# A change to a kernel

A Trainium2 kernel in Tile for eight cores. Each change is traced through the code before it is run; then its result is given, and at the end why.

## The inputs

The reference program's inputs, by name, type and shape, before any split over the cores:

~~~text
x: bfloat16 [128, 64, 128]
ctx_1024: bfloat16 [128, 64, 128]
L0_attn_Wq: bfloat16 [128, 1024]
L0_attn_bq: bfloat16 [1024]
L0_attn_Wk: bfloat16 [128, 1024]
L0_attn_bk: bfloat16 [1024]
L0_attn_Wv: bfloat16 [128, 1024]
L0_attn_bv: bfloat16 [1024]
L0_attn_Wproj: bfloat16 [1024, 128]
L0_attn_bproj: bfloat16 [128]
L0_attn_wq_feat: bfloat16 [64, 32]
L0_attn_wk_feat: bfloat16 [64, 32]
L0_xattn_Wq: bfloat16 [128, 128]
L0_xattn_bq: bfloat16 [128]
L0_xattn_Wk: bfloat16 [128, 128]
L0_xattn_bk: bfloat16 [128]
L0_xattn_Wv: bfloat16 [128, 128]
L0_xattn_bv: bfloat16 [128]
L0_xattn_Wo: bfloat16 [128, 128]
L0_xattn_bo: bfloat16 [128]
L0_ffn_W_fc: bfloat16 [512, 128]
L0_ffn_ln_w: bfloat16 [512]
L0_ffn_ln_b: bfloat16 [512]
L0_ffn_W_proj: bfloat16 [128, 512]
~~~

## The kernel

This version passes the check below.

~~~python
from functools import cache
import ml_dtypes
import numpy as np
from concourse import mybir
from concourse.libnrt import (PhysicalAddress, get_dma_mask_from_physical, logical_to_physical_core_id)
F32 = mybir.dt.float32
BF = mybir.dt.bfloat16
ACT = mybir.ActivationFunctionType
ALU = mybir.AluOpType
AX = mybir.AxisListType
_C = ("core_a", "core_b", "hbm")
def input_shard_spec():
    return {"x": (_C, None, None), "ctx_1024": (_C, None, None)}
@cache
def _routes():
    res = []
    for par in (0, 1):
        phys = [logical_to_physical_core_id(lg, par, trn_type="TRN2") for lg in range(128)]
        m = {}
        for lg, ph in enumerate(phys):
            c = lg - lg % 8
            tot = sum(bin(get_dma_mask_from_physical(phys[c + r], phys[c])).count("1") for r in range(1, 8))
            m[ph] = (lg % 8, PhysicalAddress.from_phys(phys[c]), get_dma_mask_from_physical(ph, phys[c]), tot)
        res.append(m)
    return res
def _tables():
    p = np.arange(128)
    cols = {}
    cols["idn"] = np.eye(128)
    cols["cen"] = np.eye(128) - 1.0 / 128
    cols["par2"] = (p[:, None] // 64 == np.arange(2)[None])
    cols["jh"] = (p[:, None] // 8 % 4 == np.arange(4)[None])
    cols["jm"] = -1.0 * (p[:, None] % 4 == np.arange(4)[None])
    cols["tm"] = -1e-6 * (p[:, None] // 16 == np.arange(4)[None])
    cols["mh"] = -0.5 * np.ones((128, 4))
    g = np.arange(16)
    cols["hm"] = ((np.arange(4)[:, None] == g[None] // 4)[None] & (p[:, None, None] // 32 == g[None, None] % 4)).reshape(128, 64)
    c = np.arange(8)
    cols["vm"] = (g[None, None] == (2 * c[None, :] + p[:, None] // 64)[:, :, None]).reshape(128, 128)
    cols["hb"] = (p[:, None] // 8 == g[None])
    cols["hh"] = (p[:, None] // 8 == p[None] // 8)
    cols["sel"] = (p[:, None, None] % 32 == (2 * np.arange(2)[:, None] + np.arange(128)[None] // 64)[None]).reshape(128, 256)
    off, o = {}, 0
    for k, v in cols.items():
        off[k] = (o, o + v.shape[1])
        o += v.shape[1]
    tab = np.concatenate([v.astype(np.float32) for v in cols.values()], axis=1).astype(ml_dtypes.bfloat16)
    return tab, off
def kernel(tc, ins, outs):
    nc = tc.nc
    out = outs[0]
    NOSYNC = mybir.DependencyInfo(mybir.DependencyClass.NoSync, mybir.DependencyReason.DATA)
    V, S, P, T = nc.vector, nc.scalar, nc.gpsimd, nc.tensor
    from contextlib import ExitStack
    with ExitStack() as st:
        cst = st.enter_context(tc.sbuf_pool(name="cst", bufs=1))
        big = st.enter_context(tc.sbuf_pool(name="big", bufs=1))
        hp = st.enter_context(tc.sbuf_pool(name="hp", bufs=2))
        up = st.enter_context(tc.sbuf_pool(name="up", bufs=4))
        psp = [st.enter_context(tc.psum_pool(name=f"psp{i}", bufs=n)) for i, n in enumerate((3, 3, 2))]
        cur = [0]
        chain = {}
        def ps(shape=(128, 512), dt=F32, pool=None):
            return psp[cur[0] if pool is None else pool].tile(list(shape), dt, tag="ps", name="ps")
        def dep(a, b):
            tc.add_manual_dep(a, b.name, NOSYNC, reason="order")
        def mm(key, o, l, r, start=True, stop=True, chk=False):
            i = T.matmul(o, lhsT=l, rhs=r, start=start, stop=stop, skip_group_check=chk)
            i = i.ins
            if key is not None:
                k = id(key)
                if k in chain:
                    dep(i, chain[k][1])
                chain[k] = (key, i)
            return i
        def tr(o, i, idn):
            return T.transpose(o, i, idn)
        blk = tc.block(name="main", schedule_with_timeline_sim=True)
        blk.__enter__()
        S.preload_act_table_set("natural_log_exp_and_others")
        xin = ins["x"][:, :, :].rearrange("b s d -> (b s) d")
        cin = ins["ctx_1024"][:, :, :].rearrange("b s d -> (b s) d")
        x_nat = big.tile([128, 8, 128], BF, name="x_nat")
        c_nat = big.tile([128, 8, 128], BF, name="c_nat")
        wk_n = big.tile([128, 1024], BF, name="wk_n")
        wq_n = big.tile([128, 1024], BF, name="wq_n")
        wv_n = big.tile([128, 1024], BF, name="wv_n")
        wp_n = big.tile([128, 8, 128], BF, name="wp_n")
        rows = cst.tile([64, 128], BF, name="rows")
        rows2 = cst.tile([64, 128], BF, name="rows2")
        wf = cst.tile([128, 2, 32], BF, name="wf")
        xw = big.tile([128, 4, 128], BF, name="xw")
        wfc = big.tile([128, 4, 128], BF, name="wfc")
        wpr = big.tile([128, 512], BF, name="wpr")
        tab_np, off = _tables()
        NT = tab_np.shape[1]
        tab_d = nc.inline_tensor(tab_np, name="tab_d")
        tab = cst.tile([128, NT], BF, name="tab")
        cut = off["hh"][0]
        xv = xin.rearrange("(t p) d -> p t d", p=128)
        R_BQ, R_BK, R_XQ, R_XK, R_BV, R_BP, R_XV, R_XO, R_LW, R_LB, NR = 0, 8, 16, 17, 18, 26, 27, 28, 29, 33, 37
        P.memset(rows[:], 0.0)
        P.memset(rows2[:], 0.0)
        def rowload(eng, nm, r0, n):
            eng.dma_start(out=(rows if r0 < R_BV else rows2)[r0:r0 + n, :], in_=ins[nm][:].rearrange("(r f) -> r f", r=n))
        nc.sync.dma_start(out=wk_n[:], in_=ins["L0_attn_Wk"][:, :])
        nc.scalar.dma_start(out=tab[:, 0:cut], in_=tab_d[:, 0:cut])
        for qi, nm in ((1, "L0_attn_wk_feat"), (0, "L0_attn_wq_feat")):
            for j in range(2):
                P.dma_start(out=wf[64 * j:64 * j + 64, qi, :], in_=ins[nm][:, :])
        nc.sync.dma_start(out=x_nat[:], in_=xv)
        nc.scalar.dma_start(out=wq_n[:], in_=ins["L0_attn_Wq"][:, :])
        nc.sync.dma_start(out=c_nat[:], in_=cin.rearrange("(t p) d -> p t d", p=128))
        rowload(nc.scalar, "L0_attn_bq", R_BQ, 8)
        rowload(nc.scalar, "L0_attn_bk", R_BK, 8)
        for i, nm in enumerate(("L0_xattn_Wq", "L0_xattn_Wk", "L0_xattn_Wv", "L0_xattn_Wo")):
            nc.sync.dma_start(out=xw[:, i, :], in_=ins[nm][:, :])
        rowload(nc.scalar, "L0_xattn_bq", R_XQ, 1)
        rowload(nc.scalar, "L0_xattn_bk", R_XK, 1)
        nc.sync.dma_start(out=tab[:, cut:NT], in_=tab_d[:, cut:NT])
        nc.sync.dma_start(out=wv_n[:], in_=ins["L0_attn_Wv"][:, :])
        nc.sync.dma_start(out=wp_n[:], in_=ins["L0_attn_Wproj"][:, :].rearrange("(c p) d -> p c d", p=128))
        rowload(nc.sync, "L0_attn_bv", R_BV, 8)
        rowload(nc.sync, "L0_attn_bproj", R_BP, 1)
        rowload(nc.sync, "L0_xattn_bv", R_XV, 1)
        rowload(nc.sync, "L0_xattn_bo", R_XO, 1)
        nc.sync.dma_start(out=wfc[:], in_=ins["L0_ffn_W_fc"][:, :].rearrange("(c p) d -> p c d", p=128))
        nc.sync.dma_start(out=wpr[:], in_=ins["L0_ffn_W_proj"][:, :])
        rowload(nc.sync, "L0_ffn_ln_w", R_LW, 4)
        rowload(nc.sync, "L0_ffn_ln_b", R_LB, 4)
        def tb(nm):
            return tab[:, off[nm][0]:off[nm][1]]
        E = cst.tile([64, 4, 4, 128], BF, name="E")
        P.tensor_copy(out=E[:].rearrange("k t g (j f) -> k (t g j) f", f=32),
                      in_=tab[0:64, 0:64].unsqueeze(2).to_broadcast([64, 64, 32]))
        idn, cen, par2 = tb("idn"), tb("cen"), tb("par2")
        hm = tb("hm").rearrange("p (g h) -> p g h", g=4)
        vm, hb, hh = tb("vm").rearrange("p (c h) -> p c h", c=8), tb("hb"), tb("hh")
        sel = tb("sel").rearrange("p (a m) -> p a m", a=2)
        f0, f1 = off["jh"][0], off["mh"][1]
        tabf = cst.tile([128, f1 - f0], F32, name="tabf")
        V.tensor_copy(out=tabf[:], in_=tab[:, f0:f1])
        jh, jm, tm, mhalf = (tabf[:, off[k][0] - f0:off[k][1] - f0] for k in ("jh", "jm", "tm", "mh"))
        EB = cst.tile([128, 4, 128], BF, name="EB")
        P.memset(EB[:], 0.0)
        BO = cst.tile([128, 128], BF, name="BO")
        P.memset(BO[:], 0.0)
        L0 = cst.tile([128, 128], BF, name="L0")
        P.memset(L0[:], 0.0)
        P.memset(L0[0:1, :], 1.0)
        bvbd = big.tile([128, 8, 65], BF, name="bvbd")
        onesc = cst.tile([128, 128], BF, name="onesc")
        P.memset(onesc[:], -1.0)
        ones32 = cst.tile([128, 128], F32, name="ones32")
        P.memset(ones32[:], 1.0)
        RT, mx = [], []
        for H in range(2):
            r_ = cst.tile([128, 128], BF, name=f"RT{H}")
            P.memset(r_[64:128, :], 1.0)
            RT.append(r_)
            m_ = cst.tile([128, 4, 4, 32], BF, name=f"mx{H}")
            P.memset(m_[:], 0.0)
            mx.append(m_)
        vaug = big.tile([128, 16, 8, 9], BF, name="vaug")
        P.memset(vaug[:], 1.0)
        wc = big.tile([128, 4, 130], BF, name="wc")
        P.memset(wc[:], 1.0)
        PARTS = [(0, 0, 4), (1, 0, 2), (1, 2, 2)]
        z3s = {}
        for k, n in (((0, 0), 4), ((1, 0), 2), ((1, 2), 2)):
            z3s[k] = big.tile([128, n, 129], F32, name=f"z3_{k[0]}{k[1]}")
            P.memset(z3s[k][:, :, 128:129], 128e-5 ** 0.5)
        epsc = cst.tile([128, 1], F32, name="epsc")
        P.memset(epsc[:], 1e-5)
        every = [big.tile([128, 7, 128 * n], BF, name=f"every{i}") for i, (_, _, n) in enumerate(PARTS)]
        dni, ksi, rti, lnx, x1Ti = [], [], [], [], []
        late, lastpow = [None], [None]
        def evac(o, i, on):
            i = (S.copy if on == "S" else V.tensor_copy)(out=o, in_=i)
            if on == "V":
                late[0] = i.ins
        def trans8(src_of, n=8):
            p = ps((128, n, 128), BF)
            for i in range(n):
                tr(p[:, i, :], src_of(i), idn)
            return p
        xT = big.tile([128, 1024], BF, name="xT")
        wT = {}
        def wtrans(nm, wn):
            p = trans8(lambda i: wn[:, 128 * i:128 * i + 128])
            w = big.tile([128, 8, 128], BF, name="wT" + nm)
            (S.copy if nm == "v" else V.tensor_copy)(out=w[:], in_=p[:])
            wT[nm] = w
        def xtrans(H):
            p = trans8(lambda i: x_nat[:, 4 * H + i, :], 4)
            (V.tensor_copy if H else S.copy)(out=xT[:].rearrange("d (t p) -> d t p", t=8)[:, 4 * H:4 * H + 4], in_=p[:])
        wkf = big.tile([128, 512], BF, name="wkf")
        wqf = big.tile([128, 512], BF, name="wqf")
        def fold(nm, qi, dst):
            for j in range(2):
                p = ps((128, 8, 32))
                sl = slice(64 * j, 64 * j + 64)
                for c in range(8):
                    mm(None, p[:, c, :], wT[nm][sl, c, :], wf[sl, qi, :])
                (V.tensor_copy if j else S.copy)(out=dst[:].rearrange("d (c j f) -> d j c f", c=8, j=2)[:, j], in_=p[:])
        cols = cst.tile([128, 64], F32, name="cols")
        colb = cst.tile([128, 64], BF, name="colb")
        bqk = cst.tile([128, 4], F32, name="bqk")
        bqi = []
        cq = cst.tile([128, 64], BF, name="cq")
        xqk = cst.tile([128, 2], F32, name="xqk")
        def rowcols():
            p = ps((128, 64), BF)
            tr(p[:], rows[:], idn[0:64, 0:64])
            V.tensor_copy(out=xqk[:], in_=p[:, R_XQ:R_XK + 1])
            V.tensor_copy(out=cq[:], in_=p[:])
        def qkbias():
            p = ps()
            for c in range(8):
                for j in range(2):
                    i = 2 * (c % 2) + j
                    sl = slice(64 * j, 64 * j + 64)
                    o = p[32 * i:32 * i + 32, c // 2:c // 2 + 1]
                    mm(p, o, wf[sl, 0, :], cq[sl, R_BQ + c:R_BQ + c + 1], True, False)
                    mm(p, o, wf[sl, 1, :], cq[sl, R_BK + c:R_BK + c + 1], False, True)
            bqi.append(V.tensor_copy(out=bqk[:], in_=p[:, 0:4]).ins)
        def smallcols():
            p = ps((128, 64), BF)
            tr(p[:], rows2[:], idn[0:64, 0:64])
            V.tensor_copy(out=cols[:], in_=p[:])
            V.tensor_copy(out=colb[:], in_=p[:])
        Mh = big.tile([128, 16, 128], BF, name="Mh")
        bvi = []
        def mprep():
            wpm = cst.tile([128, 8], F32, name="wpm")
            dep(V.tensor_reduce(out=wpm[:], in_=wp_n[:], axis=AX.X, op=ALU.add).ins, dni[0])
            P.tensor_scalar(out=wpm[:], in0=wpm[:], scalar1=1.0 / 128, scalar2=None, op0=ALU.mult)
            wp_c = big.tile([128, 8, 128], BF, name="wp_c")
            bvi.append(P.tensor_tensor(out=wp_c[:], in0=wp_n[:], in1=wpm[:].unsqueeze(2).to_broadcast([128, 8, 128]),
                                          op=ALU.subtract).ins)
            return wp_c
        def mprep2(wp_c):
            for j in range(2):
                for hf in range(2):
                    p = ps((128, 4, 128))
                    for i in range(4):
                        c = 4 * hf + i
                        mm(None, p[:, i, :], wT["v"][64 * j:64 * j + 64, c, :], wp_c[64 * j:64 * j + 64, c, :])
                    dst = Mh[:].rearrange("d (c j) o -> d j c o", j=2)[:, j, 4 * hf:4 * hf + 4, :]
                    (V.tensor_copy if hf else S.copy)(out=dst, in_=p[:])
        def bprep(wp_c):
            P.tensor_tensor(out=bvbd[:, :, 0:64].rearrange("p c (t h) -> p c t h", t=4),
                            in0=colb[:, R_BV:R_BV + 8].unsqueeze(2).unsqueeze(3).to_broadcast([128, 8, 4, 16]),
                            in1=vm.unsqueeze(2).to_broadcast([128, 8, 4, 16]), op=ALU.mult)
            P.tensor_copy(out=bvbd[:, :, 64], in_=colb[:, R_BV:R_BV + 8])
            p = ps()
            for c in range(8):
                mm(p, p[0:65, 0:128], bvbd[:, c, :], wp_c[:, c, :], c == 0, c == 7, True)
            mm(p, p[64:65, 0:128], colb[:, R_BP:R_BP + 1], cen, False, True, True)
            V.tensor_tensor(out=EB[0:64], in0=p[0:64, 0:128].unsqueeze(1).to_broadcast([64, 4, 128]),
                            in1=tm[0:64].unsqueeze(2).to_broadcast([64, 4, 128]), op=ALU.mult)
            S.copy(out=EB[64:65], in_=p[64:65, 0:128].unsqueeze(1).to_broadcast([1, 4, 128]))
        xwT = big.tile([128, 4, 128], BF, name="xwT")
        cT = big.tile([128, 1024], BF, name="cT")
        KT = big.tile([128, 16, 64], BF, name="KT")
        Kbd = big.tile([128, 16, 4, 64], BF, name="Kbd")
        WQ, WK, WV, WO = range(4)
        bq_s = cst.tile([128, 1], F32, name="bq_s")
        sm = 8.0 ** -0.5
        def xprep():
            p = trans8(lambda i: xw[:, i, :], 3)
            V.tensor_copy(out=xwT[:, 0:3, :], in_=p[:])
        def xprep_o():
            p = ps()
            mm(None, p[:, 0:128], xw[:, WO, :], cen)
            V.tensor_copy(out=xwT[:, WO, :], in_=p[:, 0:128])
        def cprep():
            p = trans8(lambda i: c_nat[:, i, :])
            V.tensor_copy(out=cT[:].rearrange("d (t p) -> d t p", t=8), in_=p[:])
        def kproj():
            for hf in range(2):
                p = ps()
                mm(None, p[:], xwT[:, WK, :], cT[:, 512 * hf:512 * hf + 512])
                S.activation(out=KT[:, 8 * hf:8 * hf + 8, :].rearrange("p b k -> p (b k)"), in_=p[:], func=ACT.Identity,
                             bias=xqk[:, 1:2], scale=1.0)
        flag = cst.tile([1, 1], mybir.dt.int32, name="flag")
        qb = cst.tile([1, 1], F32, name="qb")
        def gram():
            p = ps()
            mm(None, p[:, 0:128], xwT[:, WQ, :], xwT[:, WQ, :])
            gm = cst.tile([128, 128], F32, name="gm")
            st2 = cst.tile([128, 2], F32, name="st2")
            V.tensor_tensor(out=gm[:], in0=p[:, 0:128], in1=hh, op=ALU.mult)
            V.tensor_reduce(out=st2[:, 0:1], in_=gm[:], axis=AX.X, op=ALU.add, apply_absolute_value=True)
            V.tensor_tensor(out=st2[:, 1:2], in0=xqk[:, 0:1], in1=xqk[:, 0:1], op=ALU.mult)
            st2b = cst.tile([128, 2], BF, name="st2b")
            V.tensor_scalar(out=st2b[:], in0=st2[:], scalar1=1.01, scalar2=None, op0=ALU.mult)
            return st2b
        def gram2(st2b):
            p = ps((128, 2, 128))
            for i in range(2):
                mm(None, p[0:1, i, :], st2b[:, i:i + 1], idn)
            m2 = cst.tile([1, 2], F32, name="mq2")
            V.tensor_reduce(out=m2[:], in_=p[0:1], axis=AX.X, op=ALU.max)
            V.tensor_scalar(out=qb[:], in0=m2[:, 0:1], scalar1=143.0 / 88.0, scalar2=m2[:, 1:2], op0=ALU.mult, op1=ALU.add)
        def scorebound():
            ksq = cst.tile([128, 1024], BF, name="ksq")
            kt = KT[:].rearrange("p b k -> p (b k)")
            for hf in range(2):
                sl = slice(512 * hf, 512 * hf + 512)
                ki = V.tensor_tensor(out=ksq[:, sl], in0=kt[:, sl], in1=kt[:, sl], op=ALU.mult)
            dep(ksi[0], ki.ins)
            p = ps((128, 8, 16))
            for t in range(8):
                mm(None, p[:, t, :], ksq[:, 128 * t:128 * t + 128], hb)
            st1 = cst.tile([128, 1], F32, name="st1")
            st1b = cst.tile([128, 1], BF, name="st1b")
            V.tensor_reduce(out=st1[:], in_=p[:].rearrange("p t h -> p (t h)"), axis=AX.X, op=ALU.max)
            V.tensor_scalar(out=st1b[:], in0=st1[:], scalar1=1.01, scalar2=None, op0=ALU.mult)
            return st1b
        def scorebound2(st1b):
            p = ps()
            mm(None, p[0:1, 0:128], st1b[:], idn)
            m1 = cst.tile([1, 1], F32, name="mk1")
            V.tensor_reduce(out=m1[:], in_=p[0:1, 0:128], axis=AX.X, op=ALU.max)
            (V.tensor_scalar(out=flag[:], in0=m1[:], scalar1=qb[:], scalar2=4900.0 / 11.0, op0=ALU.mult,
                                       op1=ALU.is_le).ins)
        def kbd(hf):
            if hf == 0:
                P.tensor_scalar(out=bq_s[:], in0=xqk[:, 0:1], scalar1=sm, scalar2=None, op0=ALU.mult)
            for j in range(4):
                P.tensor_scalar(out=Kbd[:, 8 * hf:8 * hf + 8, j, :], in0=KT[:, 8 * hf:8 * hf + 8, :],
                                scalar1=jh[:, j:j + 1], scalar2=None, op0=ALU.mult)
        def xprep_b():
            p = ps()
            mm(p, p[0:1, 0:128], colb[:, R_XO:R_XO + 1], cen, True, False)
            mm(p, p[0:1, 0:128], colb[:, R_XV:R_XV + 1], xwT[:, WO, :], False, True)
            V.tensor_copy(out=BO[0:1, :], in_=p[0:1, 0:128])
        def xprep2():
            for hf in range(2):
                p = ps((128, 8, 8, 8))
                for i in range(8):
                    b = 8 * hf + i
                    for jj in range(2):
                        mm(None, p[64 * jj:64 * jj + 64, i], cT[:, 64 * b:64 * b + 64],
                           xwT[:, WV, :].rearrange("c (g j d) -> c j g d", g=8, j=2)[:, jj])
                dep(S.copy(out=vaug[:, 8 * hf:8 * hf + 8, :, 0:8], in_=p[:]).ins, lnx[-1])
        cb = cst.tile([128, 128], F32, name="cb")
        hmn = cst.tile([128, 128], F32, name="hmn")
        def fprep():
            asum = cst.tile([128, 2], F32, name="asum")
            for i, w in ((0, wfc[:].rearrange("p c d -> p (c d)")), (1, wpr[:])):
                ja = up.tile([128, 512], BF, name="ja")
                dep(S.activation(out=ja[:], in_=w, func=ACT.Abs, accum_out=asum[:, i:i + 1]).ins, rti[-1])
            return asum
        def fprep1(asum):
            p = ps()
            mm(None, p[:, 0:2], ones32[:], asum[:])
            thr = cst.tile([128, 2], F32, name="thr")
            nth = cst.tile([128, 2], F32, name="nth")
            V.tensor_scalar(out=thr[:], in0=p[:, 0:2], scalar1=0.5 / 65536, scalar2=0.5e-6, op0=ALU.mult, op1=ALU.add)
            V.tensor_scalar(out=nth[:], in0=thr[:], scalar1=-1.0, scalar2=None, op0=ALU.mult)
            return thr, nth
        def fprep1b(tn):
            thr, nth = tn
            tern = []
            for i, w in ((0, wfc[:].rearrange("p c d -> p (c d)")), (1, wpr[:])):
                a = cst.tile([128, 512], BF, name=f"ta{i}")
                b = cst.tile([128, 512], BF, name=f"tb{i}")
                q = cst.tile([128, 512], BF, name=f"tq{i}")
                dep(V.tensor_scalar(out=a[:], in0=w, scalar1=thr[:, i:i + 1], scalar2=None, op0=ALU.is_gt).ins, late[0])
                dep(V.tensor_scalar(out=b[:], in0=w, scalar1=nth[:, i:i + 1], scalar2=None, op0=ALU.is_lt).ins, late[0])
                P.tensor_tensor(out=q[:], in0=a[:], in1=b[:], op=ALU.subtract)
                tern.append(q)
            return tern
        wfpT = big.tile([128, 8, 128], BF, name="wfpT")
        wfT, wpT = wfpT[:, 0:4, :].rearrange("d c h -> d (c h)"), wfpT[:, 4:8, :]
        wpc = big.tile([128, 4, 128], BF, name="wpc")
        lnbb = cst.tile([128, 4, 128], BF, name="lnbb")
        def fprep2(tern):
            p = trans8(lambda i: tern[i // 4][:, 128 * (i % 4):128 * (i % 4) + 128])
            p2 = ps()
            for c in range(4):
                mm(None, p2[:, c:c + 1], tern[1][:, 128 * c:128 * c + 128], onesc[:, 0:1])
            return p, p2
        def fprep2b(pp, after):
            p, p2 = pp
            dep(V.tensor_copy(out=wfpT[:], in_=p[:]).ins, after)
            wbar = cst.tile([128, 4], F32, name="wbar")
            V.tensor_scalar(out=wbar[:], in0=p2[:, 0:4], scalar1=1.0 / 128, scalar2=None, op0=ALU.mult)
            bc = [128, 4, 128]
            P.tensor_tensor(out=wpc[:], in0=wpT, in1=wbar[:].unsqueeze(2).to_broadcast(bc), op=ALU.add)
            P.tensor_tensor(out=wc[:, :, 0:128], in0=wpc[:], in1=cols[:, R_LW:R_LW + 4].unsqueeze(2).to_broadcast(bc), op=ALU.mult)
            P.tensor_copy(out=lnbb[:], in_=colb[:, R_LB:R_LB + 4].unsqueeze(2).to_broadcast(bc))
        def fprep3():
            p = ps()
            for c in range(4):
                mm(p, p[:, 0:128], onesc[:], wc[:, c, 0:128], c == 0, c == 3)
            V.tensor_copy(out=hmn[:], in_=p[:, 0:128])
            p = ps()
            for c in range(4):
                mm(p, p[:, 0:128], lnbb[:, c, :], wpc[:, c, :], c == 0, c == 3)
            V.tensor_copy(out=cb[:], in_=p[:, 0:128])
        def rsqrt(v, nm, n=4, eps=None):
            y = hp.tile([128, n], F32, name=f"rs_y{nm}{n}")
            if eps is not None:
                P.tensor_scalar(out=v[:], in0=v[:], scalar1=eps, scalar2=None, op0=ALU.add)
            lastpow[0] = P.tensor_tensor(out=y[:], in0=v[:], in1=mhalf[:, 0:n], op=ALU.pow).ins
            return y
        def lnstat(zs, n):
            ss = hp.tile([128, n], F32, name=f"lss{n}")
            for u in range(n):
                junk = up.tile([128, 129], BF, name="lj3")
                if n == 4:
                    V.scalar_tensor_tensor(out=junk[:], in0=zs[:, u, :], scalar=1.0 / 128, in1=zs[:, u, :], op0=ALU.mult,
                                           op1=ALU.mult, accum_out=ss[:, u:u + 1])
                    continue
                S.activation(out=junk[:], in_=zs[:, u, :], func=ACT.Square, scale=128.0 ** -0.5,
                             accum_out=ss[:, u:u + 1])
            return rsqrt(ss, "l", n)
        def lnmul(zs, rs, dst, n=4):
            n = dst.shape[1]
            V.tensor_tensor(out=dst, in0=zs, in1=rs[:].unsqueeze(2).to_broadcast([128, n, 128]), op=ALU.mult)
        def lnorm(zs, dst, act):
            ss = hp.tile([128, 4], F32, name="lsn")
            for u in range(4):
                junk = up.tile([128, 128], BF, name="lj")
                S.activation(out=junk[:], in_=zs[:, u, :], func=ACT.Square, scale=128.0 ** -0.5, accum_out=ss[:, u:u + 1])
            if act:
                rs = hp.tile([128, 4], F32, name="lrs")
                S.activation(out=rs[:], in_=ss[:], func=ACT.Ln, bias=epsc[:], scale=1.0)
                lnx.append(S.activation(out=rs[:], in_=rs[:], func=ACT.Exp, scale=-0.5).ins)
            else:
                rs = rsqrt(ss, "l", 4, 1e-5)
            lnmul(zs[:], rs, dst)
        kp = big.tile([128, 8, 512], BF, name="kp")
        qp = big.tile([128, 4, 1024], BF, name="qp")
        GT = big.tile([128, 16, 16, 32], BF, name="GT")
        CP = big.tile([128, 16, 4, 128], BF, name="CP")
        x1T, x1s, x2s, qns, QTs, KSs, Rs, xcs, x2Ts, x2cs, gTs, FY, Oss = ([None] * 2 for _ in range(13))
        Sps, zos, sqs, ycs = {}, {}, {}, []
        last_exp = [None]
        def attn_k(H, ts=range(4)):
            for tH in ts:
                t = 4 * H + tH
                p = ps()
                mm(None, p[:], xT[:, 128 * t:128 * t + 128], wkf[:])
                ki = S.activation(out=kp[:, t, :], in_=p[:], func=ACT.Exp)
        def attn_q(H, gs=range(4)):
            T0 = 512 * H
            for g in gs:
                p = ps()
                mm(None, p[:], wqf[:, 128 * g:128 * g + 128], xT[:, T0:T0 + 512])
                qi = S.activation(out=qp[:, g, T0:T0 + 512], in_=p[:], func=ACT.Exp, bias=bqk[:, g:g + 1], scale=1.0)
                if H and g == 3:
                    dep(qi.ins, lnx[-1])
        def attn_g(H, on, tHs=range(4)):
            for tH in tHs:
                t = 4 * H + tH
                for par in range(2):
                    p = ps()
                    sl = slice(64 * par, 64 * par + 64)
                    mm(None, p[:], x_nat[sl, t, :], kp[sl, t, :])
                    evac(GT[:, 2 * t + par].rearrange("d h f -> d (h f)"), p[:], on[2 * tH + par])
        def attn_ks(H):
            p = ps((128, 8, 4))
            for tH in range(4):
                for g in range(4):
                    mm(None, p[:, 2 * tH:2 * tH + 2, g], kp[:, 4 * H + tH, 128 * g:128 * g + 128], par2)
            KS = hp.tile([128, 8, 4, 16], BF, name="KS")
            ksi.append(V.tensor_tensor(out=KS[:], in0=p[:].unsqueeze(3).to_broadcast([128, 8, 4, 16]),
                                       in1=hm.unsqueeze(1).to_broadcast([128, 8, 4, 16]), op=ALU.mult).ins)
            KSs[H] = KS
        def attn_d(H):
            T0, KS = 512 * H, KSs[H]
            p = ps((128, 4, 16))
            for b in range(8):
                par = b % 2
                for g in range(4):
                    mm(p, p[64 * par:64 * par + 64, b // 2, :], qp[:, g, T0 + 64 * b:T0 + 64 * b + 64], KS[:, b, g, :],
                       g == 0, g == 3)
            dn = hp.tile([128, 64], F32, name="dn")
            (V.tensor_scalar(out=dn[:], in0=p[:].rearrange("p t h -> p (t h)"), scalar1=1e-6, scalar2=None,
                                       op0=ALU.add).ins)
            R = hp.tile([128, 64], BF, name="R")
            with nc.allow_low_precision(reason="bf16 operand"):
                dni.append(V.reciprocal(out=R[:], in_=dn[:]).ins)
            Rs[H] = R
        def attn_rt(H):
            R = Rs[H]
            p = ps((64, 128), BF)
            tr(p[:], R[:], idn)
            rti.append((V.tensor_copy if H else S.copy)(out=RT[H][0:64, :], in_=p[:]).ins)
        def attn_e(H):
            T0 = 512 * H
            qn = hp.tile([128, 4, 512], BF, name="qn")
            for g in range(4):
                p = ps((128, 4, 128))
                for tH in range(4):
                    mm(None, p[:, tH, :], E[:, tH, g, :], RT[H][0:64, :])
                V.tensor_tensor(out=qn[:, g, :], in0=qp[:, g, T0:T0 + 512], in1=p[:].rearrange("p t k -> p (t k)"),
                                op=ALU.mult)
            qns[H] = qn
        def attn_c(H, on, bs=range(8)):
            for b in bs:
                bb = 8 * H + b
                p = ps((128, 4, 128))
                for g in range(4):
                    for i in range(4):
                        mm(None, p[32 * i:32 * i + 32, g, :], GT[:, bb, 4 * g + i, :], Mh[:, 4 * g + i, :])
                evac(CP[:, bb], p[:], on[b])
        def attn_z1(H):
            zos[H] = z = ps((128, 4, 128))
            for tH in range(4):
                t = 4 * H + tH
                mm(z, z[:, tH, :], xT[:, 128 * t:128 * t + 128], cen, tH == 0, False, True)
                mm(z, z[:, tH, :], RT[H][:], EB[:, tH, :], False, False, True)
        def attn_z(H):
            qn, z = qns[H], zos[H]
            for tH in range(4):
                for g in range(4):
                    for par in range(2):
                        b = 2 * tH + par
                        mm(z, z[64 * par:64 * par + 64, tH, :], qn[:, g, 64 * b:64 * b + 64], CP[:, 8 * H + b, g, :],
                           False, g == 3, True)
            x1 = hp.tile([128, 4, 128], BF, name="x1")
            lnorm(z, x1[:], True)
            x1s[H] = x1
        def attn_t(H):
            x1 = x1s[H]
            p = trans8(lambda i: x1[:, i, :], 4)
            xt = hp.tile([128, 4, 128], BF, name="x1T")
            x1Ti.append(V.tensor_copy(out=xt[:].rearrange("d u p -> d p u"), in_=p[:].rearrange("d t k -> d (t k)").rearrange("d (p u) -> d p u", u=4)).ins)
            x1T[H] = xt
        def xattn_q(H):
            p = ps()
            mm(None, p[:].rearrange("d (p u) -> d p u", u=4), xwT[:, WQ, :], x1T[H][:].rearrange("d u p -> d p u"))
            QT = hp.tile([128, 8, 64], BF, name="QT")
            S.activation(out=QT[:].rearrange("p b q -> p (b q)"), in_=p[:], func=ACT.Identity, bias=bq_s[:], scale=sm)
            QTs[H] = QT
        nmxs = [None, None]
        def xattn_m(H, safe):
            QT = QTs[H]
            if not safe:
                for dp in range(2):
                    for r in range(4):
                        A = ps((128, 2, 4, 64))
                        rs = slice(32 * r, 32 * r + 32)
                        for i in range(2):
                            for par in range(2):
                                b = 4 * dp + 2 * i + par
                                mm(None, A[64 * par:64 * par + 64, i].rearrange("p j k -> p (j k)"), QT[rs, b, :],
                                   Kbd[rs, 8 * H + b].rearrange("p j k -> p (j k)"))
                        V.tensor_reduce(out=mx[H][:, 2 * dp:2 * dp + 2, r, 0:4], in_=A[:], axis=AX.X, op=ALU.max)
                p = trans8(lambda i: mx[H][:, i].rearrange("p r j -> p (r j)"), 4)
                nmx = hp.tile([128, 512], BF, name="nmx")
                V.tensor_scalar(out=nmx[:], in0=p[:].rearrange("m t q -> m (t q)"), scalar1=-1.0, scalar2=None, op0=ALU.mult)
                nmxs[H] = nmx
        def xattn_s(H, rp, safe):
                QT, nmx = QTs[H], nmxs[H]
                Sp = [ps((128, 8, 64)), ps((128, 8, 64))]
                prs = [(r, rp % 2) for r in (2 * (rp // 2), 2 * (rp // 2) + 1)]
                if not safe:
                    for Si, (r, jp) in zip(Sp, prs):
                        rs = slice(32 * r, 32 * r + 32)
                        mm(Si, Si[:].rearrange("p b q -> p (b q)"), sel[rs, jp, :], nmx[rs, :], True, False, True)
                for b in range(8):
                    for Si, (r, jp) in zip(Sp, prs):
                        rs = slice(32 * r, 32 * r + 32)
                        mm(Si, Si[:, b, :], Kbd[rs, 8 * H + b, 2 * jp:2 * jp + 2, :].rearrange("p j k -> p (j k)"),
                           QT[rs, b, :], safe, True, not safe)
                Sps[H, rp] = []
                for Si, (r, jp) in zip(Sp, prs):
                    Pt = up.tile([128, 8, 64], BF, name="Pt")
                    ei = S.activation(out=Pt[:].rearrange("p b q -> p (b q)"), in_=Si[:].rearrange("p b q -> p (b q)"),
                                      func=ACT.Exp)
                    last_exp[0] = ei.ins
                    Sps[H, rp].append((2 * r + jp, Pt))
        def xattn_pv(H, rp):
                if rp == 0:
                    Oss[H] = [ps((128, 4, 8, 9), pool=2), ps((128, 4, 8, 9), pool=2)]
                Os = Oss[H]
                for pr, Pt in Sps[H, rp]:
                    for b in range(8):
                        for jj in range(2):
                            sl = slice(64 * jj, 64 * jj + 64)
                            mm(None, Os[jj][64 * (b % 2):64 * (b % 2) + 64, b // 2, pr, :], Pt[sl, b, :],
                               vaug[sl, 8 * H + b, pr, :])
        def xattn_c(H):
            Os = Oss[H]
            xc = hp.tile([128, 4, 128], BF, name="xc")
            xcs[H] = xc
            for jj in range(2):
                rc = up.tile([128, 4, 8], F32, name="rc")
                V.reciprocal(out=rc[:], in_=Os[jj][:, :, :, 8])
                V.tensor_tensor(out=xc[:].rearrange("p t (g j d) -> p j t g d", g=8, j=2)[:, jj], in0=Os[jj][:, :, :, 0:8],
                                in1=rc[:].unsqueeze(3).to_broadcast([128, 4, 8, 8]), op=ALU.mult)
        def xattn_t(H):
            xc = xcs[H]
            p = trans8(lambda i: xc[:, i, :], 4)
            xcT = hp.tile([128, 4, 128], BF, name="xcT")
            V.tensor_copy(out=xcT[:].rearrange("d u p -> d p u"), in_=p[:].rearrange("d t k -> d (t k)").rearrange("d (p u) -> d p u", u=4))
            xcs[H] = xcT
        def xattn_o1(H):
            zos[H] = z = ps((128, 4, 128))
            for u in range(4):
                mm(z, z[:, u, :], x1T[H][:, u, :], cen, u == 0, False, True)
                mm(z, z[:, u, :], L0[:], BO[:], False, False, True)
        def xattn_o2(H):
            xcT, z = xcs[H], zos[H]
            for u in range(4):
                mm(z, z[:, u, :], xcT[:, u, :], xwT[:, WO, :], False, True, True)
            x2 = hp.tile([128, 4, 128], BF, name="x2")
            lnorm(z, x2[:], H == 0)
            x2s[H] = x2
        def ffn_t(H):
            x2 = x2s[H]
            p = trans8(lambda i: x2[:, i, :], 4)
            x2T = hp.tile([128, 512], BF, name="x2T")
            xi = V.tensor_copy(out=x2T[:].rearrange("d (u p) -> d u p", u=4), in_=p[:])
            while H and ycs:
                dep(ycs.pop(), xi.ins)
            x2Ts[H] = x2T
            gTs[H] = hp.tile([128, 4, 512], BF, name="gT")
        def ffn_c(H):
            x2cs[H] = hp.tile([128, 4, 128], F32, name="x2c")
            i = P.tensor_tensor(out=x2cs[H][:], in0=x2s[H][:], in1=cb[:].unsqueeze(1).to_broadcast([128, 4, 128]), op=ALU.add)
            if H:
                dep(i.ins, lastpow[0])
        def ffn_h(H, cs):
            x2T, gT = x2Ts[H], gTs[H]
            for c in cs:
                p = ps()
                mm(None, p[:], wfT[:, 128 * c:128 * c + 128], x2T[:])
                gi = S.activation(out=gT[:, c, :], in_=p[:], func=ACT.Gelu)
                dep(gi.ins, last_exp[0])
                sqs[H, c] = hp.tile([128, 512], BF, name=f"sq{c}")
                e = ("PPVV", "PVSS")[H][c]
                if e != "S":
                    (V if e == "V" else P).tensor_tensor(out=sqs[H, c][:], in0=gT[:, c, :], in1=gT[:, c, :], op=ALU.mult)
            for c in cs:
                if H and c >= 2:
                    S.activation(out=sqs[H, c][:], in_=gT[:, c, :], func=ACT.Square)
        def ffn_y(H):
            gT = gTs[H]
            Ys = [ps((128, 2, 256)) for _ in range(2)]
            for c in range(4):
                for u in range(4):
                    Y = Ys[u // 2]
                    mm(Y, Y[:, u % 2, 0:129], gT[:, c, 128 * u:128 * u + 128], wc[:, c, 0:129], c == 0 and u % 2 == 0, False, True)
            for c in range(4):
                for u in range(4):
                    Y = Ys[u // 2]
                    mm(Y, Y[:, u % 2, 129:130], sqs[H, c][:, 128 * u:128 * u + 128], wc[:, c, 128:129], False, c == 3, True)
            FY[H] = Ys
        def ffn_z1(H):
            Ys = FY[H]
            ss = hp.tile([128, 4, 2], F32, name="ss")
            for w in range(2):
                V.tensor_scalar(out=ss[:, 2 * w:2 * w + 2, :], in0=Ys[w][:, :, 128:130], scalar1=1.0 / 512, scalar2=None, op0=ALU.mult)
            vv = hp.tile([128, 4], F32, name="vv")
            V.tensor_tensor(out=vv[:], in0=ss[:, :, 0], in1=ss[:, :, 0], op=ALU.mult)
            vi = V.scalar_tensor_tensor(out=vv[:], in0=ss[:, :, 1], scalar=1e-5, in1=vv[:], op0=ALU.add, op1=ALU.subtract)
            rs = rsqrt(vv, "f")
            yc = hp.tile([128, 4, 128], F32, name="yc")
            for u in range(4):
                yi = V.scalar_tensor_tensor(out=yc[:, u, :], in0=hmn[:], scalar=ss[:, u, 0:1], in1=Ys[u // 2][:, u % 2, 0:128],
                                            op0=ALU.mult, op1=ALU.add)
                dep(yi.ins, vi.ins)
                if H == 0 and u:
                    ycs.append(yi.ins)
            return rs, yc
        def ffn_z2(H, us, vy):
            (vv, yc), x2c = vy, x2cs[H]
            n = len(us)
            z3 = z3s[H, us[0]]
            for i, u in enumerate(us):
                V.scalar_tensor_tensor(out=z3[:, i, 0:128], in0=yc[:, u, :], scalar=vv[:, u:u + 1],
                                       in1=x2c[:, u, :], op0=ALU.mult, op1=ALU.add)
            return z3[:, :, 0:128], lnstat(z3, n)
        def ffn_z3(H, u0, zr):
            lnmul(zr[0], zr[1], x3[H, u0][:])
        oview = out[:, :, :].rearrange("b s d -> (b s) d").rearrange("(r h p u) d -> p r h u d", r=8, h=2, u=4)
        def send(cc, i):
            H, u0, n = PARTS[i]
            src = x3[H, u0]
            mine = src[:].rearrange("p u d -> p (u d)")
            for arm in tc.SwitchCoreId([mybir.EngineType.Pool, mybir.EngineType.SP], n=256):
                rank, dst, mask, tot = _routes()[arm.node_id_4 & 1][arm.pa.phys]
                if rank == 0:
                    nc.sync.dma_start(out=oview[:, 0, H, u0:u0 + n], in_=src[:])
                    cc.wait_inc(cc.sems[i], tot, acquire=[every[i][:]])
                    nc.sync.dma_start(out=oview[:, 1:8, H, u0:u0 + n].rearrange("p r u d -> p r (u d)"), in_=every[i][:])
                else:
                    cc.remote_dma(every[i][:, rank - 1], mine, remote_sem=cc.sems[i], local_sem=cc.sems[3], pid=dst.pnc,
                                  routing_id=dst.rid, dma_engine_mask=mask)
                    if i == 2:
                        cc.wait_inc(cc.sems[3], 3 * bin(mask).count("1"), acquire_for_writing=[x[:] for x in x3.values()],
                                    block_collective=True)
        x3 = {(H, u0): big.tile([128, n, 128], BF, name=f"x3_{H}{u0}") for H, u0, n in PARTS}
        A, B, C = 0, 1, 2
        def at(pool, f, *a):
            cur[0] = pool
            return f(*a)
        with tc.manual_schedule(engines={mybir.EngineType.PE}):
            at(A, wtrans, "k", wk_n)
            at(A, fold, "k", 1, wkf)
            at(B, xtrans, 0)
            at(B, wtrans, "q", wq_n)
            at(A, attn_k, 0, (0, 1))
            at(B, fold, "q", 0, wqf)
            at(A, attn_k, 0, (2, 3))
            at(C, rowcols)
            at(C, cprep)
            at(B, qkbias)
            at(A, attn_q, 0, (0,))
            at(C, xprep)
            at(A, attn_q, 0, (1,))
            at(C, kproj)
            at(A, attn_q, 0, (2,))
            st2b = at(B, gram)
            at(A, attn_q, 0, (3,))
            at(A, attn_ks, 0)
            at(B, gram2, st2b)
            st1b = at(C, scorebound)
            at(A, attn_d, 0)
            at(C, scorebound2, st1b)
            at(B, xtrans, 1)
            at(B, wtrans, "v", wv_n)
            at(C, smallcols)
            at(C, xprep_o)
            at(C, xprep_b)
            wp_c = at(B, mprep)
        blk.__exit__(None, None, None)
        def body(safe, cc):
            with tc.block(name=f"body{int(safe)}", schedule_with_timeline_sim=True):
                cc.rebase()
                with tc.manual_schedule(engines={mybir.EngineType.PE}):
                    at(A, attn_rt, 0)
                    asum = fprep()
                    at(A, attn_e, 0)
                    at(B, attn_k, 1)
                    at(A, attn_g, 0, "SSSVSVSV", (0, 1))
                    at(B, mprep2, wp_c)
                    at(A, attn_g, 0, "SSSVSVSV", (2, 3))
                    at(C, bprep, wp_c)
                    kbd(0)
                    tn = at(C, fprep1, asum)
                    at(B, attn_q, 1, (0, 1))
                    at(A, attn_c, 0, "SVSVSVSV")
                    tern = fprep1b(tn)
                    at(B, attn_ks, 1)
                    at(A, attn_z1, 0)
                    at(B, attn_q, 1, (2,))
                    at(A, attn_z, 0)
                    at(B, attn_q, 1, (3,))
                    at(C, xprep2)
                    at(A, attn_t, 0)
                    at(B, attn_g, 1, "SVSVSVSV", (0,))
                    at(B, attn_d, 1)
                    at(A, xattn_q, 0)
                    at(B, attn_g, 1, "SVSVSVSV", (1,))
                    at(B, attn_rt, 1)
                    at(A, xattn_m, 0, safe)
                    at(A, xattn_s, 0, 0, safe)
                    at(B, attn_g, 1, "SVSVSVSV", (2,))
                    at(B, attn_e, 1)
                    fprep2b(at(C, fprep2, tern), x1Ti[-1])
                    kbd(1)
                    at(A, xattn_s, 0, 1, safe)
                    at(C, xattn_pv, 0, 0)
                    at(B, attn_g, 1, "SVSVSVSV", (3,))
                    at(A, xattn_s, 0, 2, safe)
                    at(C, xattn_pv, 0, 1)
                    at(B, attn_c, 1, "SVSVSVSV", (0, 1))
                    at(A, xattn_s, 0, 3, safe)
                    at(C, xattn_pv, 0, 2)
                    at(B, attn_c, 1, "SVSVSVSV", (2, 3, 4, 5))
                    at(C, xattn_pv, 0, 3)
                    at(A, xattn_c, 0)
                    at(B, attn_c, 1, "SVSVSVSV", (6, 7))
                    at(B, attn_z1, 1)
                    at(B, attn_z, 1)
                    at(A, xattn_t, 0)
                    at(A, fprep3)
                    at(A, xattn_o1, 0)
                    at(A, xattn_o2, 0)
                    at(B, attn_t, 1)
                    at(B, xattn_q, 1)
                    at(A, xattn_o1, 1)
                    at(A, ffn_t, 0)
                    at(B, xattn_m, 1, safe)
                    at(B, xattn_s, 1, 0, safe)
                    at(B, xattn_s, 1, 1, safe)
                    at(C, xattn_pv, 1, 0)
                    at(B, xattn_s, 1, 2, safe)
                    at(C, xattn_pv, 1, 1)
                    at(B, xattn_s, 1, 3, safe)
                    at(C, xattn_pv, 1, 2)
                    at(C, xattn_pv, 1, 3)
                    ffn_c(0)
                    at(A, ffn_h, 0, (0, 1))
                    at(B, xattn_c, 1)
                    at(B, xattn_t, 1)
                    at(A, ffn_h, 0, (2, 3))
                    at(B, xattn_o2, 1)
                    at(A, ffn_y, 0)
                    v0 = ffn_z1(0)
                    at(B, ffn_t, 1)
                    ffn_c(1)
                    at(B, ffn_h, 1, (0, 1, 2, 3))
                    ffn_z3(0, 0, ffn_z2(0, range(4), v0))
                    at(C, ffn_y, 1)
                    v1 = ffn_z1(1)
            send(cc, 0)
            with tc.block(name=f"tail{int(safe)}", schedule_with_timeline_sim=True):
                z1a = ffn_z2(1, (0, 1), v1)
                ffn_z3(1, 0, z1a)
                z1b = ffn_z2(1, (2, 3), v1)
            send(cc, 1)
            with tc.block(name=f"end{int(safe)}", schedule_with_timeline_sim=True):
                ffn_z3(1, 2, z1b)
            send(cc, 2)
        ok = nc.values_load(flag[0:1, 0:1], min_val=0, max_val=1)
        with tc.collective(replica_groups=[list(range(8))], shared_outs=[e[:] for e in every], sems=4) as cc:
            cc.wait_entry_barrier(synchronizes=[e[:] for e in every])
            with tc.If(ok > 0) as cmp:
                body(True, cc)
            with cmp.Else():
                body(False, cc)
~~~

## The check

Each version is built for the chip and then run in the instruction-level simulator with its race detector on. The run must end, and the outputs must be finite and agree with the reference within bounds. A version can fail by a data race, a semaphore race, a deadlock, NaN or inf, wrong values, a read of memory that it has not written, or a refusal by the build. The simulator fills memory that was never written with NaN and refuses most reads of bytes that still belong to an earlier tile. Tile gives a tile its slot at its first write; tiles of one tag take their slots in the order in which the code first writes them, while other ready work may be reordered; a deadlock over slots is found when the kernel is built.

## Change 1, to the kernel above

~~~diff
--- before.py
+++ after.py
@@ -422,13 +422,18 @@
             n = dst.shape[1]
             V.tensor_tensor(out=dst, in0=zs, in1=rs[:].unsqueeze(2).to_broadcast([128, n, 128]), op=ALU.mult)
         def lnorm(zs, dst, act):
-            ss = hp.tile([128, 4], F32, name="lsn")
-            for u in range(4):
+            st = hp.tile([128, 2, 6], F32, name="lst")
+            ms = hp.tile([128, 4, 2], F32, name="lsn")
+            for u in range(2):
                 junk = up.tile([128, 128], BF, name="lj")
-                S.activation(out=junk[:], in_=zs[:, u, :], func=ACT.Square, scale=128.0 ** -0.5, accum_out=ss[:, u:u + 1])
+                S.activation(out=junk[:], in_=zs[:, u, :], func=ACT.Square, scale=128.0 ** -0.5, accum_out=ms[:, u, 1:2])
+                V.bn_stats(out=st[:, u, :], in_=zs[:, 2 + u, :])
+            for u in range(2):
+                V.bn_aggr(out=ms[:, 2 + u, :], in_=st[:, u, :])
+            ss = ms[:, :, 1]
             if act:
                 rs = hp.tile([128, 4], F32, name="lrs")
-                S.activation(out=rs[:], in_=ss[:], func=ACT.Ln, bias=epsc[:], scale=1.0)
+                S.activation(out=rs[:], in_=ss, func=ACT.Ln, bias=epsc[:], scale=1.0)
                 lnx.append(S.activation(out=rs[:], in_=rs[:], func=ACT.Exp, scale=-0.5).ins)
             else:
                 rs = rsqrt(ss, "l", 4, 1e-5)
@@ -491,16 +496,17 @@
             p = ps((64, 128), BF)
             tr(p[:], R[:], idn)
             rti.append((V.tensor_copy if H else S.copy)(out=RT[H][0:64, :], in_=p[:]).ins)
-        def attn_e(H):
+        def attn_e(H, gs=range(4)):
             T0 = 512 * H
-            qn = hp.tile([128, 4, 512], BF, name="qn")
-            for g in range(4):
+            if gs[0] == 0:
+                qns[H] = hp.tile([128, 4, 512], BF, name="qn")
+            qn = qns[H]
+            for g in gs:
                 p = ps((128, 4, 128))
                 for tH in range(4):
                     mm(None, p[:, tH, :], E[:, tH, g, :], RT[H][0:64, :])
                 V.tensor_tensor(out=qn[:, g, :], in0=qp[:, g, T0:T0 + 512], in1=p[:].rearrange("p t k -> p (t k)"),
                                 op=ALU.mult)
-            qns[H] = qn
         def attn_c(H, on, bs=range(8)):
             for b in bs:
                 bb = 8 * H + b
@@ -743,40 +749,42 @@
                     at(A, attn_g, 0, "SSSVSVSV", (0, 1))
                     at(B, mprep2, wp_c)
                     at(A, attn_g, 0, "SSSVSVSV", (2, 3))
-                    at(C, bprep, wp_c)
                     kbd(0)
                     tn = at(C, fprep1, asum)
-                    at(B, attn_q, 1, (0, 1))
-                    at(A, attn_c, 0, "SVSVSVSV")
+                    at(A, attn_c, 0, "SVSVSVSV", (0, 1, 2, 3))
+                    at(C, bprep, wp_c)
+                    at(A, attn_c, 0, "SVSVSVSV", (4, 5, 6, 7))
                     tern = fprep1b(tn)
+                    at(A, attn_z1, 0)
+                    at(B, attn_q, 1, (0,))
+                    at(A, attn_z, 0)
+                    at(B, attn_q, 1, (1, 2))
                     at(B, attn_ks, 1)
-                    at(A, attn_z1, 0)
-                    at(B, attn_q, 1, (2,))
-                    at(A, attn_z, 0)
+                    at(C, xprep2)
                     at(B, attn_q, 1, (3,))
-                    at(C, xprep2)
+                    at(B, attn_g, 1, "VVSVSVSV", (0,))
                     at(A, attn_t, 0)
-                    at(B, attn_g, 1, "SVSVSVSV", (0,))
                     at(B, attn_d, 1)
                     at(A, xattn_q, 0)
-                    at(B, attn_g, 1, "SVSVSVSV", (1,))
+                    at(B, attn_g, 1, "VVSVSVSV", (1,))
                     at(B, attn_rt, 1)
                     at(A, xattn_m, 0, safe)
                     at(A, xattn_s, 0, 0, safe)
-                    at(B, attn_g, 1, "SVSVSVSV", (2,))
-                    at(B, attn_e, 1)
+                    at(B, attn_g, 1, "VVSVSVSV", (2,))
+                    at(A, xattn_s, 0, 1, safe)
+                    at(C, xattn_pv, 0, 0)
                     fprep2b(at(C, fprep2, tern), x1Ti[-1])
                     kbd(1)
-                    at(A, xattn_s, 0, 1, safe)
-                    at(C, xattn_pv, 0, 0)
-                    at(B, attn_g, 1, "SVSVSVSV", (3,))
+                    at(B, attn_g, 1, "VVSVSVSV", (3,))
                     at(A, xattn_s, 0, 2, safe)
                     at(C, xattn_pv, 0, 1)
                     at(B, attn_c, 1, "SVSVSVSV", (0, 1))
+                    at(B, attn_e, 1, (0, 1))
                     at(A, xattn_s, 0, 3, safe)
                     at(C, xattn_pv, 0, 2)
                     at(B, attn_c, 1, "SVSVSVSV", (2, 3, 4, 5))
                     at(C, xattn_pv, 0, 3)
+                    at(B, attn_e, 1, (2, 3))
                     at(A, xattn_c, 0)
                     at(B, attn_c, 1, "SVSVSVSV", (6, 7))
                     at(B, attn_z1, 1)
~~~

### Trace

1. Hunks in order.
 - `lnorm`: two rows of `zs` keep the ScalarE Square with `accum_out`, now into `ms[:, u, 1:2]`. Two go through `V.bn_stats` into `st[:, u, :]` and `V.bn_aggr` into `ms[:, 2 + u, :]`. `ss` becomes the strided view `ms[:, :, 1]`. New hp tags are `lst` and a reshaped `lsn`.
 - `attn_e`: gains `gs`, and `qn` is made when `gs[0] == 0`.
 - `body`, first part: `bprep` moves between the halves of `attn_c(0)`. `attn_q(1)`, `attn_ks(1)`, `attn_z1(0)`, `attn_z(0)` and `xprep2` are reordered (PSUM pools A, B, C).
 - `body`, second part: `attn_g(1)` uses "VVSVSVSV". `xattn_s(0,1)` and `xattn_pv(0,0)` move ahead of `fprep2` and `kbd(1)`. `attn_e(1)` is split in two around `attn_c(1)`.

2. `lnorm` coverage. Is any entry of `ss` unwritten? For u=0 the code writes `ms[:,0,1]` and `bn_aggr` later writes `ms[:,2,0:2]`; for u=1 it writes `ms[:,1,1]` and `ms[:,3,0:2]`. Column 1 is therefore written for all four rows. Entries `ms[:,0,0]` and `ms[:,1,0]` stay unwritten, but `ss = ms[:, :, 1]` names only column 1, so neither the Ln nor `rsqrt` reads them.

3. `lnorm` values. `bn_aggr` gives a mean and a variance, while the Square path gives a mean square. They agree only if rows have zero mean. In `attn_z1` x is multiplied by `cen`; `Mh` and the bias come from `wp_c`, which has its row mean subtracted, and `cen`. In `xattn_o1`/`xattn_o2` the terms are `cen`, `BO`, and `xwT[:, WO]`, itself made with `cen`. The means are zero up to bf16 rounding, so the two statistics match closely.

4. `lnorm` engines. `bn_stats` has one PSUM input, 128 fp32 elements, and an SBUF output of six fp32, the tile's last dimension. ScalarE and VectorE now read one bank of `z`; the Trainium skill's PSUM page says two engines in one bank and quadrant collide, reads included. Both accesses are to one tile, and Tile orders same-bank pairs of two engines, so they are serialized. For `act` false, `rsqrt(ss, ...)` evaluates `v[:]` on a view; `jh[:, j:j + 1]` shows views being sliced again. The name `st` is local to `lnorm`, so the `ExitStack` is not touched.

5. `attn_e` split. Does a read of `qns[1]` precede its making? `attn_e(1, (0, 1))` starts with `gs[0] == 0` and makes the tile, `(2, 3)` fetches it, and `attn_z(1)` follows both. The default `range(4)` has first element 0, so H=0 is unchanged. Each g takes one B bank and gives it back after one VectorE multiply.

6. `bprep` move. `EB` is first read in `attn_z1(0)`, which comes after the second half of `attn_c(0)`, hence after `bprep`. `bprep` takes one C bank, released by the `EB` writes. `fprep1` before it takes one C bank, released by the `thr` write. Two banks serve these.

7. `attn_q`/`xprep2`. For H=1, g=3 adds `dep(qi.ins, lnx[-1])`, and `xprep2` also uses `lnx[-1]`. `attn_z(0)`, which appends to `lnx`, is written before both. `attn_d(1)` needs `qp` for g=0..3 and `KSs[1]`; `attn_q` 3 and `attn_ks` both precede it. `xprep2` takes two C tiles of one bank each (512 fp32 = 2048 bytes), each released by its ScalarE copy into `vaug`, which is ordered behind `lnx[-1]`, already issuable.

8. `attn_g(1, "VVSVSVSV")`. Indices 2*tH+par run over 0..7 in an eight-letter string, and only index 0 changes engine. `late[0]` is read by `fprep1b` before these evacuations are traced, so its edges still point at `attn_c(0)`.

9. The C pool around `fprep2`. The banks are `enumerate((3, 3, 2))`, so pool 2 has two slots of tag "ps". The new order is
 - `at(A, xattn_s, 0, 1, safe)`
 - `at(C, xattn_pv, 0, 0)`
 - `fprep2b(at(C, fprep2, tern), x1Ti[-1])`
 - ... `at(C, xattn_pv, 0, 1)`, `(0, 2)`, `(0, 3)`, then `at(A, xattn_c, 0)`.

 In `xattn_pv(0, 0)`, `rp == 0` makes `Oss[0] = [ps((128, 4, 8, 9), pool=2), ps((128, 4, 8, 9), pool=2)]`. Each is 288 fp32 = 1152 bytes, one padded bank. The first b already writes both (`Os[jj]`, jj = 0 and 1), so both C slots are taken here.

10. When do they come free? A tile's release depends on all its accessors: the matmuls of `xattn_pv(0, 0..3)`, then `V.reciprocal` and the multiply in `xattn_c(0)`. Neither `Oss` tile can be released before the last `xattn_pv(0, 3)` matmul has run.

11. Does `fprep2` need a C slot in between? It runs with `cur[0] = 2`. `trans8` does `p = ps((128, 8, 128), BF)`, 2048 bytes, one bank from pool 2, then `p2 = ps()` asks for another. The first transpose is the first write of `p`, so it needs a slot while both are held by `Oss[0]`.

12. Can the tensor engine pass over it? The body is under `tc.manual_schedule(engines={mybir.EngineType.PE})`, so TensorE's order is the written one. The eight transposes of `fprep2` stand ahead of the matmuls of `xattn_pv(0, 1)`. The transposes wait for an `Oss` slot; that slot waits for `xattn_c(0)`; that waits for `xattn_pv(0, 3)`; and that stands behind the transposes on TensorE. The cycle is closed. In the text before the change `fprep2` stood ahead of `xattn_pv(0, 0)`, so its two banks were freed by `fprep2b` first.

13. Could some other bank serve? 3+3+2 are all eight PSUM banks, and `ps` chooses the pool by `cur`. No tile of pool C other than `Oss` is live to give way. The same sequence occurs in both `body(True)` and `body(False)`.

14. The second split of `attn_e` and `xattn_s(0,1)` in pool A each use PSUM tiles released by VectorE or ScalarE without help from later TensorE work, so they add no further cycle over banks.

15. Weighing: the `lnorm` rewrite and the moves of steps 5 to 8 close. The two-slot cycle of steps 9 to 12 holds on every schedule that keeps TensorE's written order, and it concerns slots, so it should appear while the kernel is built, before any data is computed. The forecast is a deadlock over the C banks, with `fprep2` waiting behind `Oss[0]`.

Verdict before the run: it deadlocks (chance of passing: 4 in 100).

### Result

The version deadlocked.

~~~text
concourse.bass_interp.DeadlockException: Deadlock detected!
Tile ps_1073 (needed by I-1074, InstMatmult from kernel.py::77) is waiting for a slot of tag 'ps' (without tag= or offset=, a tile's tag is its name) of pool 'psp2' (bufs=2); all of that tag's slots are held by ps_1039, ps_1040.
If the tiles on a line above must be live at the same time, raise bufs= for their tag or give some of them another tag.
Core 0, ins I-1075, InstMatmult from kernel.py::77 deadlocked waiting for instruction I-1074, InstMatmult from kernel.py::77 to start in instruction I-1075
Core 0, ins I-1076, InstMatmult from kernel.py::77 deadlocked waiting for instruction I-1075, InstMatmult from kernel.py::77 to start in instruction I-1076
Core 0, ins I-1078, InstMatmult from kernel.py::77 deadlocked waiting for instruction I-1077, InstMatmult from concourse/kernels/
~~~

## Trying a fix

Steps 9 to 12 found this fault: ps_1073 is the `p` of `fprep2`, first written by I-1074, and ps_1039 and ps_1040 are the `Oss[0]` pair filling `psp2`. A repair must write `fprep2` before `xattn_pv(0, 0)`; the last line is cut.

~~~diff
--- before.py
+++ after.py
@@ -773,6 +773,6 @@
                     at(B, attn_g, 1, "VVSVSVSV", (2,))
                     at(A, xattn_s, 0, 1, safe)
+                    fprep2b(at(C, fprep2, tern), x1Ti[-1])
                     at(C, xattn_pv, 0, 0)
-                    fprep2b(at(C, fprep2, tern), x1Ti[-1])
                     kbd(1)
                     at(B, attn_g, 1, "VVSVSVSV", (3,))
~~~

`fprep2` now takes the two C banks that the copies of `xprep2` release, and `fprep2b` frees both through VectorE reads before `Oss[0]` needs them. `xattn_s(0, 1)` still precedes it: two calls write four `Pt` tiles, exactly the four slots of their tag in `up`. The remaining risk is a fault that the deadlock hid, chiefly in `bn_stats`, the strided `accum_out`, or the numerical bounds. The split of `attn_e` holds no bank across later TensorE work. Chance of passing: 88 in 100.

The patched version passed the check.

The pass confirms that writing `fprep2` before `xattn_pv(0, 0)` cures the deadlock, and the rest of the change stays; the patched version was not run on a chip. It gives up `xattn_pv(0, 0)` ahead of `fprep2` on TensorE. "A repair must write `fprep2` before `xattn_pv(0, 0)`" is too strong: by the code, after `xattn_c(0)` and before `fprep3` would also break the cycle.

## Why change 1 failed

The deciding rule is that a tag has `bufs` slots, which the message shows, and that Tile frees a slot only after all accessors of its tile, which the message does not print; step 10 applies it. The cycle also needs TensorE to keep the written order, as in step 12.

In the first kernel, `fprep2` and `fprep2b` stood before `xattn_pv(0, 0)`, so the reads that free both C banks waited for nothing behind `Oss[0]`.

On a chip. The build stops while the instructions are being ordered, so no program exists and nothing reaches a chip.

The trace in hindsight. The forecast was right, and by the true cause: steps 9 to 12 decide the case and hold.

The deadlock itself did not settle steps 2 to 4 on `bn_stats`, since the build stopped first. The patched version keeps those lines and passed, which agrees with these steps. It also keeps the split of `attn_e`, the moved `bprep`, the reordered `attn_q` and `xprep2`, and "VVSVSVSV", which agrees with steps 5 to 8 and 14. No run tested any of these hunks alone.

To carry over. When a change reorders calls that share a small PSUM pool on a manually ordered engine, list which tiles stay live across the moved call. Where they leave too few slots of the tag for that call, check that no instruction needed to free one stands behind the call's first write on that engine.
